# A change to a kernel

A Trainium2 kernel in raw Bass. Each change is traced through the code before it is run; then its result is given, and at the end why.

## The inputs

From the reference program:

~~~python
kernel_name = 'mk_prb_d1_jaxref_r4_01b6f6'
~~~

The reference program's inputs, by name, type and shape:

~~~text
L0_attn_X: float32 [8, 1024, 256]
L0_attn_W_Q: float32 [8, 256, 32]
L0_attn_W_K: float32 [8, 256, 32]
L0_attn_W_V: float32 [8, 256, 32]
L0_attn_W_G: float32 [256, 256]
L0_attn_W_O: float32 [256, 256]
L0_attn_gn_weight: float32 [256]
L0_attn_gn_bias: float32 [256]
L0_ffn_w_gate: float32 [704, 256]
L0_ffn_w_up: float32 [704, 256]
L0_ffn_w_down: float32 [256, 704]
~~~

## The kernel

This version passes the check below. Parts that the changes do not touch are left out, as marked.

~~~python
import math
from contextlib import ExitStack
import numpy as np
import concourse.bass as bass
from concourse import mybir
F32 = mybir.dt.float32
F16 = mybir.dt.float16
BF16 = mybir.dt.bfloat16
F32R = mybir.dt.float32r
ALU = mybir.AluOpType
ACT = mybir.ActivationFunctionType
AX_X = mybir.AxisListType.X
P = 128
B, S, D = 8, 1024, 256
H, HD = 8, 32
G = 2
HG = H // G
F = 704
GW = 256
CHUNKS = S // P
TILES = B * CHUNKS
KD = D // P
KF = -(-F // P)
FL = F - (KF - 1) * P
NW = 2 * F // P
BLOCK = 16
SLOTS = 8
RING = 8
EPS = 1e-5
SCALE_BASE = 128
GROW = 2.0**22 * 16 / 15
LEAST = 2.0**22 * (1 + 2.0**-7)
DOWN = 1 - 2.0**-23
SIX = 6.0 - 2.0**-20
ORDER = [*range(HG), *(HG + (r - 1) % HG for r in range(HG))]
def tables():
# ... lines 37 to 49 left out
    causal = np.tile((np.arange(P)[None, :] >= np.arange(P)[:, None])[:, None, :], (1, G, 1))
    by_head = np.eye(P) - np.kron(np.eye(HG), np.full((HD, HD), 1.0 / HD))
    return dict(cos=by_chunk(cos), sin=by_chunk(sin), causal=causal.reshape(P, G * P), ident=np.eye(P), by_head=by_head)
def block_kernel(nc, x, xT, w_qkvg_d, w_o, gn_d, w_gu_d, w_down_d, cos_d, sin_d, causal_d, ident_d, by_head_d, out):
    x_t = x.rearrange("b s d -> (b s) d")
    out_t = out.rearrange("b s d -> (b s) d")
    with ExitStack() as ctx:
        def sb(name, shape, dt=F32):
            return ctx.enter_context(nc.sbuf_tensor(name, shape, dt))
        def sem(name):
            return ctx.enter_context(nc.semaphore(name))
        w_qkvg = sb("w_qkvg", [P, 8, D])
        w_out = sb("w_out", [P, KD, D])
        w_out_hi = sb("w_out_hi", [P, KD, D], F32R)
        w_out_lo = sb("w_out_lo", [P, KD, D], F32R)
        w_qkvg_hi = sb("w_qkvg_hi", [P, KD, 4 * D], F32R)
        w_qkvg_lo = sb("w_qkvg_lo", [P, KD, 4 * D], F32R)
        w_gu_hi = sb("w_gu_hi", [P, KD, 2 * F], F32R)
        w_gu_lo = sb("w_gu_lo", [P, KD, 2 * F], F32R)
        w_dn_hi = sb("w_dn_hi", [P, KF, D], F32R)
        w_dn_lo = sb("w_dn_lo", [P, KF, D], F32R)
        w_sum = sb("w_sum", [P, 8])
        w_mean = sb("w_mean", [P, 8])
        gn = sb("gn", [P, 2, D])
# ... lines 74 to 85 left out
        NBW = (NW * D + KD * F) // BLOCK
# ... lines 87 to 90 left out
        x_in = sb("x_in", [P, SLOTS, D])
# ... lines 92 to 126 left out
        zT_hi = sb("zT_hi", [P, KD, P], F32R)
# ... lines 128 to 138 left out
        hq = sb("hq", [P, KF * P])
        hT_hi = sb("hT_hi", [P, KF, P], F32R)
        hT_lo = sb("hT_lo", [P, KF - 1, P], F32R)
        y_out = sb("y_out", [P, 2, D])
        bank0 = ctx.enter_context(nc.psum_tensor("bank0", [P, 512], F32))
        bank1 = ctx.enter_context(nc.psum_tensor("bank1", [P, 512], F32))
        quad = ctx.enter_context(nc.psum_tensor("quad", [P, HG + 1, 512], F32))
        bank7 = ctx.enter_context(nc.psum_tensor("bank7", [P, 512], F32))
        bank = [bank0[:, :], bank1[:, :]] + [quad[:, r, :] for r in range(HG + 1)] + [bank7[:, :]]
# ... lines 148 to 154 left out
        b_y = bank[7][:, 0:D]
        b_zT = bank[7][:, D:2 * D]
        b_hT = [bank[2], bank[3]]
        b_out = bank[6][:, 0:D]
        ident_landed = sem("ident_landed")
        by_head_landed = sem("by_head_landed")
        qkvg_landed = sem("qkvg_landed")
# ... lines 162 to 186 left out
        wo_high = sem("wo_high")
        wo_low = sem("wo_low")
# ... lines 189 to 191 left out
        stored = sem("stored")
        x_peak = sem("x_peak")
        masked0 = sem("masked0")
        h_inverted = sem("h_inverted")
        summed = sem("summed")
        rope_sin = sem("rope_sin")
        xT_low = sem("xT_low")
        rope_cos = sem("rope_cos")
        x_stats = sem("x_stats")
# ... lines 201 to 251 left out
        out_ready = sem("out_ready")
# ... lines 253 to 267 left out
        down_l1 = sem("down_l1")
# ... lines 269 to 271 left out
        def exists(t):
            return 0 <= t < TILES
        def kept(t):
            return t % CHUNKS < CHUNKS - 1
        def kept_upto(t):
            return t // CHUNKS * (CHUNKS - 1) + min(t % CHUNKS + 1, CHUNKS - 1)
        def later(t):
            return t % CHUNKS > 0
        def later_upto(t):
            return t // CHUNKS * (CHUNKS - 1) + t % CHUNKS
        def blocks(ap):
            return ap.rearrange("p (b k) -> p b k", k=BLOCK)
        def heads(ap):
            return ap.rearrange("p (h d) -> p h d", d=HD)
        def quarter(r):
            return slice(r * HD, (r + 1) * HD)
        def place(g, r):
            return quarter((r + g) % HG)
        def pairs(ap):
            return ap.rearrange("p (n t) -> p n t", t=2)
        def pieces(ap):
            return ap.rearrange("p (b c) -> p b c", c=GW)
        def tiles(ap):
            return ap.rearrange("p (k c) -> p k c", c=P)
        def spread(ap, k=BLOCK):
            return ap.unsqueeze(2).broadcast_to([P, ap.shape[1], k])
        def bounds(n):
            return PARTS[n], slice(PARTS[n].start // BLOCK, PARTS[n].stop // BLOCK)
        def weight_group(m):
            n, k = divmod(m, 2)
            if n < GU_PARTS:
                cols = GU_COLS[n]
                return w_gu_hi[:, k, cols], w_gu_lo[:, k, cols], lambda b: b[:, 0:cols.stop - cols.start]
            a, z = ((0, 4), (4, KF))[k]
            cols = slice((n - GU_PARTS) * P, (n - GU_PARTS + 1) * P)
            return w_dn_hi[:, a:z, cols], w_dn_lo[:, a:z, cols], lambda b: tiles(b[:, 0:(z - a) * P])
        block = ctx.enter_context(nc.Block())
        @block.sync
        def _(sp):
            def load(t):
                if t >= SLOTS:
                    sp.wait_ge(summed, t - SLOTS + 1)
                if t >= 2:
                    sp.wait_ge(loaded[t % 2], 16 * (t // 2))
                sp.dma_start(x_in[:, t % SLOTS, :], x_t[t * P:(t + 1) * P, :]).then_inc(loaded[t % 2], 16)
            def load_turned(t):
                if t >= SLOTS:
                    sp.wait_ge(x_low, t - SLOTS + 1)
                if t >= 2:
                    sp.wait_ge(xT_loaded[t % 2], 16 * (t // 2))
                sp.dma_start(xT_in[:, t % SLOTS], xT[t]).then_inc(xT_loaded[t % 2], 16)
            def store(t):
                sp.wait_ge(summed, t + 1)
                if t >= 1:
                    sp.wait_ge(stored, 16 * t)
                sp.dma_start(out_t[t * P:(t + 1) * P, :], y_out[:, t % 2, :]).then_inc(stored, 16)
            def load_gate_up(n):
                first, last = PARTS[n].start // D, PARTS[n].stop // D
                sp.dma_start(raw[:, PARTS[n]].rearrange("p (j d) -> p j d", d=D),
                             w_gu_d[:, first:last, :]).then_inc(w_landed[n], 16)
            load(0)
            load_gate_up(0)
            sp.dma_start(by_head[:], by_head_d).then_inc(by_head_landed, 16)
            load_gate_up(1)
            load(1)
            sp.dma_start(w_qkvg[:], w_qkvg_d).then_inc(qkvg_landed, 16)
            load_turned(0)
            load_gate_up(2)
            sp.dma_start(cos[:, 0, :], cos_d[:, 0, :]).then_inc(tables_landed[0], 16)
            sp.dma_start(sin[:, 0, :], sin_d[:, 0, :]).then_inc(tables_landed[0], 16)
            load_turned(1)
            load(2)
            sp.dma_start(causal[:], causal_d).then_inc(mask_landed, 16)
            for k in range(2):
                sp.dma_start(gn[:, k, :], gn_d[k:k + 1, :].broadcast_to([P, D])).then_inc(gn_landed, 16)
            for r in range(KD):
                sp.dma_start(raw[:, PARTS[GU_PARTS + r]], w_down_d[:, r, :]).then_inc(w_landed[GU_PARTS + r], 16)
            sp.dma_start(w_out[:], w_o).then_inc(wo_landed, 16)
            load(3)
            load_turned(2)
            load(4)
            sp.dma_start(cos[:, 1:, :], cos_d[:, 1:, :]).then_inc(tables_landed[1], 16)
            sp.dma_start(sin[:, 1:, :], sin_d[:, 1:, :]).then_inc(tables_landed[1], 16)
            for t in range(5, AHEAD):
                load(t)
            for t in range(3, AHEAD):
                load_turned(t)
            for t in range(TILES):
                if t + AHEAD < TILES:
                    load_turned(t + AHEAD)
                    load(t + AHEAD)
                store(t)
            sp.wait_ge(stored, 16 * TILES)
        @block.gpsimd
        def _(pool):
            pool.memset(power[:], -0.5).then_inc(cleared, 1)
            pool.memset(moments[:], 1.0).then_inc(cleared, 1)
            pool.wait_ge(cleared, 2)
            def step(i):
                if exists(i - 1):
                    t = i - 1
                    pool.wait_ge(h_peak, t + 1)
# ... lines 374 to 382 left out
                if exists(i):
                    t = i
                    pool.wait_ge(rope_cos, t + 1)
                    if t >= 1:
                        pool.wait_ge(kv_ready, kept_upto(t - 1))
                    pool.tensor_tensor(qk[:], qk_cos[:], qk_sin[:], ALU.add).then_inc(rope_add, 1)
                    if i == 0:
                        size(4)
                        divide(4)
                    if i == 1:
                        out_low_parts()
                if exists(i + 1):
                    t = i + 1
                    pool.wait_ge(x_inverted, t + 1)
                    pool.tensor_tensor(blocks(x_quot[:]), blocks(xn[:, t % 2, :]), spread(x_inv[:]), ALU.mult).then_inc(x_divided, 1)
# ... lines 398 to 400 left out
                if exists(i - 1) or exists(i + 2):
# ... lines 402 to 404 left out
                    if exists(t + 3):
                        pool.wait_ge(x_moments, t + 4)
                    pool.tensor_scalar(var_eps[:], moments[:, 1:], EPS, None, ALU.add).then_inc(var_ready, 1)
                    pool.wait_ge(var_ready, t + 4)
                    pool.tensor_tensor(rstd[:, (t + 3) % RING, 0:1 + H], var_eps[:], power[:], ALU.pow).then_inc(rstd_ready, 1)
# ... lines 410 to 426 left out
                if exists(i - 1):
                    t = i - 1
                    pool.wait_ge(y_scaled, t + 1)
                    pool.tensor_tensor(z[:], y_part[:], gate_gn[:, t % 2, 1, :], ALU.add).then_inc(z_ready, 1)
                if exists(i) and exists(i + 1):
                    t = i
# ... lines 433 to 436 left out
            def drain():
                t = TILES - 1
                pool.wait_ge(h_peak, t + 1)
                pool.tensor_scalar(h_scale[:], h_max[:], 1.0 / 6.0, 1e-12, ALU.mult, ALU.max).then_inc(h_scaled, 1)
                pool.wait_ge(h_inverted, t + 1)
                pool.tensor_tensor(blocks(h_quot[:]), blocks(h[:]), spread(h_inv[:]), ALU.mult).then_inc(h_divided, 1)
                pool.wait_ge(gate_silu, t + 1)
                pool.tensor_tensor(gate_gn[:, t % 2, :, :], gate[:].unsqueeze(1).broadcast_to([P, 2, D]), gn[:], ALU.mult).then_inc(gate_scaled, 1)
                pool.wait_ge(y_var, t + 1)
                pool.tensor_scalar(var_eps[:], moments[:, 1:], EPS, None, ALU.add).then_inc(var_ready, 1)
                pool.wait_ge(var_ready, t + 4)
                pool.tensor_tensor(rstd[:, (t + 3) % RING, 0:1 + H], var_eps[:], power[:], ALU.pow).then_inc(rstd_ready, 1)
                pool.wait_ge(rstd_ready, t + 4)
                pool.tensor_tensor(heads(y_gain[:]), heads(gate_gn[:, t % 2, 0, :]), spread(rstd[:, (t + 3) % RING, 1:1 + H], HD), ALU.mult).then_inc(gain_ready, 1)
                pool.wait_ge(y_scaled, t + 1)
                pool.tensor_tensor(z[:], y_part[:], gate_gn[:, t % 2, 1, :], ALU.add).then_inc(z_ready, 1)
            def mean_qkvg(c):
                half = slice(4 * c, 4 * c + 4)
                pool.wait_ge(qkvg_summed, 4 * (c + 1))
                pool.tensor_scalar(w_mean[:, half], w_sum[:, half], -1.0 / D, None, ALU.mult).then_inc(qkvg_mean, 1)
            def centre_qkvg():
                pool.wait_ge(qkvg_mean, 2)
                for j in range(4, 8):
                    pool.tensor_scalar(w_qkvg[:, j, :], w_qkvg[:, j, :], w_mean[:, j:j + 1], None,
                                       ALU.add).then_inc(qkvg_centred[1], 1)
            def size(n):
                cols, at = bounds(n)
                pool.wait_ge(w_scaled[n], 1)
                pool.tensor_scalar(w_scale[:, at], w_max[:, at], 1.0 / 6.0, 1e-12, ALU.mult, ALU.max).then_inc(w_sized, 1)
            def divide(n):
                cols, at = bounds(n)
                pool.wait_ge(w_scaled[n], 3)
                pool.tensor_tensor(blocks(raw[:, cols]), blocks(raw[:, cols]), spread(w_inv[:, at]), ALU.mult).then_inc(w_divided[n], 1)
            def out_low_parts():
                pool.wait_ge(wo_high, 1)
                pool.tensor_tensor(w_out_lo[:], w_out[:], w_out_hi[:].bitcast(F32), ALU.subtract).then_inc(wo_low, 1)
            for i in range(FIRST, 0):
                step(i)
            size(3)
# ... lines 476 to 480 left out
        def _(dve):
            def largest(n):
                cols, at = bounds(n)
                dve.wait_ge(w_landed[n], 16)
                dve.tensor_reduce(w_max[:, at], blocks(raw[:, cols]), AX_X, ALU.max,
                                  apply_absolute_value=True).then_inc(w_scaled[n], 1)
            def invert(n):
                cols, at = bounds(n)
                dve.wait_ge(w_scaled[n], 1)
                dve.reciprocal(w_rec[:, at], w_max[:, at]).then_inc(w_scaled[n], 1)
                dve.wait_ge(w_scaled[n], 2)
                dve.tensor_scalar(w_inv[:, at], w_rec[:, at], SIX, 1e12, ALU.mult, ALU.min).then_inc(w_scaled[n], 1)
            def divide(n):
                cols, at = bounds(n)
                dve.wait_ge(w_scaled[n], 3)
                dve.tensor_tensor(blocks(raw[:, cols]), blocks(raw[:, cols]), spread(w_inv[:, at]), ALU.mult).then_inc(w_divided[n], 1)
            def round_off(n):
                cols, at = bounds(n)
                dve.wait_ge(w_abs, n + 1)
                dve.scalar_tensor_tensor(raw[:, cols], w_magic[:, cols], LEAST, raw[:, cols],
                                         ALU.max, ALU.subtract).then_inc(w_rounded[n], 1)
                dve.wait_ge(w_rounded[n], 1)
                dve.scalar_tensor_tensor(w_grid[:, cols], w_magic[:, cols], LEAST, raw[:, cols],
                                         ALU.max, ALU.subtract).then_inc(w_rounded[n], 1)
                dve.wait_ge(w_rounded[n], 2)
                dve.wait_ge(w_sized, n + 1)
                dve.tensor_tensor(blocks(raw[:, cols]), blocks(w_grid[:, cols]), spread(w_scale[:, at]),
                                  ALU.mult).then_inc(w_rounded[n], 1)
            def low_difference(*groups):
                for m in groups:
                    hi, lo, shaped = weight_group(m)
                    dve.wait_ge(w_high, m + 1)
                    dve.tensor_tensor(lo, shaped(bank[HIGH_BANK[m]]), hi.bitcast(F32), ALU.subtract).then_inc(w_low[m], 1)
            def step(i):
                if exists(i + 1):
# ... lines 516 to 525 left out
                if exists(i - 3):
                    t = i - 3
                    dve.wait_ge(out_ready, t + 1)
                    if t >= 2:
                        dve.wait_ge(stored, 16 * (t - 1))
                    dve.tensor_tensor(y_out[:, t % 2, :], b_out, x_in[:, t % SLOTS, :], ALU.add).then_inc(summed, 1)
                if exists(i):
                    t = i
                    dve.wait_ge(qk_ready, t + 1)
# ... lines 535 to 538 left out
                    dve.wait_ge(xT_high, t + 1)
                    dve.tensor_tensor(xqT_lo[:], tiles(b_xT[:, 0:D]), xqT_hi[:].bitcast(F32), ALU.subtract).then_inc(xT_low, 1)
                    if t <= 1:
                        dve.wait_ge(tables_landed[t], 32)
# ... lines 543 to 655 left out
                    dve.tensor_tensor(probs[:, 2:4, :], quad[:, 2:4, 0:G * P], mask, ALU.mult).then_inc(masked1, 1)
            def residual(t):
                dve.wait_ge(out_ready, t + 1)
                dve.wait_ge(stored, 16 * (t - 1))
                dve.tensor_tensor(y_out[:, t % 2, :], b_out, x_in[:, t % SLOTS, :], ALU.add).then_inc(summed, 1)
            def h_low_part0(t):
                dve.wait_ge(hT_high0, t + 1)
                dve.tensor_tensor(hT_lo[:, 0:3, :], tiles(b_hT[0][:, 0:3 * P]), hT_hi[:, 0:3, :].bitcast(F32),
                                  ALU.subtract).then_inc(hT_low0, 1)
            def h_low_part1(t):
                dve.wait_ge(hT_high1, t + 1)
                dve.tensor_tensor(hT_hi[FL:P, 5, :], b_hT[1][FL:P, 2 * P:3 * P], hT_hi[FL:P, 5, :].bitcast(F32),
                                  ALU.subtract).then_inc(hT_low2, 1)
                dve.tensor_tensor(hT_lo[:, 3:5, :], tiles(b_hT[1][:, 0:2 * P]), hT_hi[:, 3:5, :].bitcast(F32),
                                  ALU.subtract).then_inc(hT_low1, 1)
            def z_low_part(t):
                dve.wait_ge(z_high, t + 1)
                dve.tensor_tensor(zT_lo[:], tiles(b_zT), zT_hi[:].bitcast(F32), ALU.subtract).then_inc(z_low, 1)
            def drain():
                t = TILES - 1
                dve.tensor_tensor(probs[:, 0:2, :], quad[:, 0:2, 0:G * P], mask, ALU.mult).then_inc(masked0, 1)
                z_low_part(t - 1)
                residual(t - 2)
                dve.wait_ge(h_abs, t + 1)
                dve.scalar_tensor_tensor(h_diff[:], h_magic[:], LEAST, h_quot[:], ALU.max, ALU.subtract).then_inc(h_diffed, 1)
                h_low_part0(t - 1)
                dve.wait_ge(squared, t + 1)
                dve.tensor_reduce(moments[:, 2:], heads(y_sq[:]), AX_X, ALU.add).then_inc(y_var, 1)
                h_low_part1(t - 1)
                dve.wait_ge(h_diffed, t + 1)
                dve.scalar_tensor_tensor(h_grid[:], h_magic[:], LEAST, h_diff[:], ALU.max, ALU.subtract).then_inc(h_gridded, 1)
                dve.wait_ge(h_gridded, t + 1)
                dve.tensor_tensor(blocks(hq[:, 0:F]), blocks(h_grid[:]), spread(h_scale[:]), ALU.mult).then_inc(h_quant, 1)
                dve.wait_ge(gain_ready, t + 1)
                dve.tensor_tensor(y_part[:], b_y[:, 0:D], y_gain[:], ALU.mult).then_inc(y_scaled, 1)
                residual(t - 1)
                h_low_part0(t)
                h_low_part1(t)
                z_low_part(t)
                residual(t)
# ... lines 696 to 700 left out
            drain()
        @block.scalar
        def _(act):
            def step(i):
                if exists(i):
                    t = i
                    if i == 2:
                        low_part(9)
                        clear_low_half()
                    act.wait_ge(x_turned, t + 1)
                    act.activation(xqT_hi[:], tiles(b_xT[:, 0:D]), ACT.Copy).then_inc(xT_high, 1)
                    if i == 0:
                        low_part(2, 3)
                        high_part(4, 5)
                        qkvg_high_part(2)
# ... lines 716 to 718 left out
                if exists(i - 2):
                    t = i - 2
                    act.wait_ge(z_turned, t + 1)
                    act.activation(zT_hi[:], tiles(b_zT), ACT.Copy).then_inc(z_high, 1)
                    act.wait_ge(h0_turned, t + 1)
                    act.activation(hT_hi[:, 0:3, :], tiles(b_hT[0][:, 0:3 * P]), ACT.Copy).then_inc(hT_high0, 1)
                    act.wait_ge(h1_turned, t + 1)
                    act.activation(hT_hi[:, 3:6, :], tiles(b_hT[1][:, 0:3 * P]), ACT.Copy).then_inc(hT_high1, 1)
                if exists(i - 1):
                    t = i - 1
                    act.wait_ge(yT_ready, t + 1)
                    act.activation(tiles(yT[:]), quad[:, 2:4, 0:P], ACT.Copy).then_inc(yT_copy, 1)
                    act.wait_ge(h_divided, t + 1)
                    act.activation(h_magic[:], h_quot[:], ACT.Abs, scale=GROW).then_inc(h_abs, 1)
# ... lines 733 to 795 left out
            def z_high_part(t):
                act.wait_ge(z_turned, t + 1)
                act.activation(zT_hi[:], tiles(b_zT), ACT.Copy).then_inc(z_high, 1)
            def h_high_part0(t):
                act.wait_ge(h0_turned, t + 1)
                act.activation(hT_hi[:, 0:3, :], tiles(b_hT[0][:, 0:3 * P]), ACT.Copy).then_inc(hT_high0, 1)
            def h_high_part1(t):
                act.wait_ge(h1_turned, t + 1)
                act.activation(hT_hi[:, 3:6, :], tiles(b_hT[1][:, 0:3 * P]), ACT.Copy).then_inc(hT_high1, 1)
            def drain():
                t = TILES - 1
                z_high_part(t - 1)
                act.wait_ge(h_divided, t + 1)
                act.activation(h_magic[:], h_quot[:], ACT.Abs, scale=GROW).then_inc(h_abs, 1)
                act.wait_ge(yT_ready, t + 1)
                act.activation(tiles(yT[:]), quad[:, 2:4, 0:P], ACT.Copy).then_inc(yT_copy, 1)
                h_high_part0(t - 1)
                act.wait_ge(y_ready, t + 1)
                act.activation(y_sq[:], b_y[:, 0:D], ACT.Square, scale=HD ** -0.5).then_inc(squared, 1)
                h_high_part1(t - 1)
                act.wait_ge(h_quant, t + 1)
                act.activation(hq[:, F:], hq[:, F - FL:F], ACT.Copy).then_inc(h_twice, 1)
                h_high_part0(t)
                h_high_part1(t)
                z_high_part(t)
            def magnitude(n):
                act.wait_ge(w_divided[n], 1)
                act.activation(w_magic[:, PARTS[n]], raw[:, PARTS[n]], ACT.Abs, scale=GROW).then_inc(w_abs, 1)
            def double(n):
                last = slice(PARTS[n].stop - FL, PARTS[n].stop)
                act.wait_ge(w_rounded[n], 3)
                act.activation(w_last[:, n - GU_PARTS, :].rearrange("p (a k) -> p a k", k=FL),
                               raw[:, last].unsqueeze(1).broadcast_to([P, 2, FL]), ACT.Copy).then_inc(w_doubled, 1)
            def high_part(*groups):
                for m in groups:
                    hi, lo, shaped = weight_group(m)
                    act.wait_ge(w_turned, m + 1)
                    act.activation(hi, shaped(bank[HIGH_BANK[m]]), ACT.Copy).then_inc(w_high, 1)
            def low_part(*groups):
                for m in groups:
                    hi, lo, shaped = weight_group(m)
                    act.wait_ge(w_rest, RESTS.index(m) + 1)
                    act.activation(lo, shaped(bank[LOW_BANK[m]]), ACT.Copy).then_inc(w_low[m], 1)
            def clear_low_half():
                for m in (2 * GU_PARTS + 1, 2 * GU_PARTS + 3):
                    act.wait_ge(w_low[m], 1)
                act.activation(w_dn_lo[FL:P, KF - 1, :], w_dn_hi[FL:P, KF - 1, :].bitcast(F32), ACT.Copy,
                               scale=0.0).then_inc(w_cleared, 1)
            def total_qkvg(c):
                act.wait_ge(qkvg_landed, 16)
                for j in range(4 * c, 4 * c + 4):
                    act.activation(w_qkvg[:, j, :], w_qkvg[:, j, :], ACT.Copy,
                                   accum_out=w_sum[:, j:j + 1]).then_inc(qkvg_summed, 1)
            def centre_qkvg():
                act.wait_ge(qkvg_mean, 1)
                for j in range(4):
                    act.activation(w_qkvg[:, j, :], w_qkvg[:, j, :], ACT.Identity, bias=w_mean[:, j:j + 1],
                                   scale=1.0).then_inc(qkvg_centred[0], 1)
            def qkvg_high_part(*groups):
                for m in groups:
                    c, k = divmod(m, KD)
                    act.wait_ge(qkvg_turned, m + 1)
                    act.activation(w_qkvg_hi[:, k, c * 2 * D:(c + 1) * 2 * D], bank[CENTRE_BANK[m]],
                                   ACT.Copy).then_inc(qkvg_high, 1)
            def qkvg_low_part(*groups):
                for m in groups:
                    c, k = divmod(m, KD)
                    act.wait_ge(qkvg_rest, m + 1)
                    act.activation(w_qkvg_lo[:, k, c * 2 * D:(c + 1) * 2 * D], bank[CENTRE_LOW_BANK[m]],
                                   ACT.Copy).then_inc(qkvg_low, 1)
            def out_high_parts():
                act.wait_ge(wo_landed, 16)
                act.activation(w_out_hi[:], w_out[:], ACT.Copy).then_inc(wo_high, 1)
            def load_functions():
                act.wait_ge(cleared, 2)
                act.activation(scratch[:], power[:], ACT.Silu)
            def negate():
                act.wait_ge(ident_landed, 16)
                act.activation(ident_neg[:], ident[:], ACT.Copy, scale=-1.0).then_inc(negated, 1)
            act.dma_start(ident[:], ident_d).then_inc(ident_landed, 16)
            load_functions()
# ... lines 877 to 884 left out
        def _(pe):
            def product(out, hi, lo, w_hi, w_lo, k, start=False, stop=False):
                pe.matmul(out, hi[:, k], w_hi[:, k], start=start, stop=False)
                pe.matmul(out, hi[:, k], w_lo[:, k], start=False, stop=False)
                return pe.matmul(out, lo[:, k], w_hi[:, k], start=False, stop=stop)
            def step(i):
# ... lines 891 to 960 left out
                if exists(i - 2):
# ... lines 962 to 966 left out
                    pe.wait_ge(hT_high0, t + 1)
                    if t >= 1:
                        pe.wait_ge(summed, t)
                    for k in range(3):
                        pe.matmul(b_out, hT_hi[:, k], w_dn_hi[:, k], start=k == 0, stop=False)
                        ins = pe.matmul(b_out, hT_hi[:, k], w_dn_lo[:, k], start=False, stop=False)
                    ins.then_inc(down_h0, 1)
                if exists(i):
                    t = i
# ... lines 976 to 1037 left out
                if exists(i - 2):
                    t = i - 2
                    pe.wait_ge(hT_high1, t + 1)
                    for k in range(3, 5):
                        pe.matmul(b_out, hT_hi[:, k], w_dn_hi[:, k], start=False, stop=False)
                        ins = pe.matmul(b_out, hT_hi[:, k], w_dn_lo[:, k], start=False, stop=False)
                    ins.then_inc(down_h1, 1)
                    pe.wait_ge(hT_low1, t + 1)
                    for k in range(3, 5):
                        pe.matmul(b_out, hT_lo[:, k], w_dn_hi[:, k], start=False, stop=False)
                    pe.matmul(b_out, hT_hi[:, 5], w_dn_hi[:, 5], start=False, stop=False)
                    pe.matmul(b_out, hT_hi[:, 5], w_dn_lo[:, 5], start=False, stop=False).then_inc(down_l1, 1)
                    pe.wait_ge(hT_low0, t + 1)
                    for k in range(3):
                        ins = pe.matmul(b_out, hT_lo[:, k], w_dn_hi[:, k], start=False, stop=False)
                    ins.then_inc(down_l0, 1)
                    if t == 0:
                        pe.wait_ge(wo_low, 1)
                    for k in range(KD):
                        pe.matmul(b_out, zT_hi[:, k], w_out_hi[:, k], start=False, stop=False)
                        ins = pe.matmul(b_out, zT_hi[:, k], w_out_lo[:, k], start=False, stop=False)
                    ins.then_inc(out_high, 1)
                if exists(i):
                    t = i
# ... lines 1062 to 1072 left out
            def turn_z(t):
                pe.wait_ge(z_ready, t + 1)
                for k in range(KD):
                    ins = pe.transpose(b_zT[:, k * P:(k + 1) * P], z[:, k * P:(k + 1) * P], ident[:])
                ins.then_inc(z_turned, 1)
            def turn_h(t):
                for j in range(3):
                    ins = pe.transpose(b_hT[0][:, j * P:(j + 1) * P], hq[:, j * P:(j + 1) * P], ident[:])
                ins.then_inc(h0_turned, 1)
                for j in range(3):
                    ins = pe.transpose(b_hT[1][:, j * P:(j + 1) * P], hq[:, (3 + j) * P:(4 + j) * P], ident[:])
                ins.then_inc(h1_turned, 1)
            def down_first(t):
                pe.wait_ge(hT_high0, t + 1)
                pe.wait_ge(summed, t)
                for k in range(3):
                    pe.matmul(b_out, hT_hi[:, k], w_dn_hi[:, k], start=k == 0, stop=False)
                    ins = pe.matmul(b_out, hT_hi[:, k], w_dn_lo[:, k], start=False, stop=False)
                ins.then_inc(down_h0, 1)
            def down_rest(t):
                pe.wait_ge(hT_high1, t + 1)
                for k in range(3, 5):
                    pe.matmul(b_out, hT_hi[:, k], w_dn_hi[:, k], start=False, stop=False)
                    ins = pe.matmul(b_out, hT_hi[:, k], w_dn_lo[:, k], start=False, stop=False)
                ins.then_inc(down_h1, 1)
                pe.wait_ge(hT_low1, t + 1)
                for k in range(3, 5):
                    pe.matmul(b_out, hT_lo[:, k], w_dn_hi[:, k], start=False, stop=False)
                pe.matmul(b_out, hT_hi[:, 5], w_dn_hi[:, 5], start=False, stop=False)
                pe.matmul(b_out, hT_hi[:, 5], w_dn_lo[:, 5], start=False, stop=False).then_inc(down_l1, 1)
                pe.wait_ge(hT_low0, t + 1)
                for k in range(3):
                    ins = pe.matmul(b_out, hT_lo[:, k], w_dn_hi[:, k], start=False, stop=False)
                ins.then_inc(down_l0, 1)
            def project_out(t):
                pe.wait_ge(z_high, t + 1)
                for k in range(KD):
                    pe.matmul(b_out, zT_hi[:, k], w_out_hi[:, k], start=False, stop=False)
                    ins = pe.matmul(b_out, zT_hi[:, k], w_out_lo[:, k], start=False, stop=False)
                ins.then_inc(out_high, 1)
                pe.wait_ge(z_low, t + 1)
                for k in range(KD):
                    ins = pe.matmul(b_out, zT_lo[:, k], w_out_hi[:, k], start=False, stop=k == KD - 1)
                ins.then_inc(out_ready, 1)
            def drain():
                t = TILES - 1
                for k in range(KD):
                    ins = pe.matmul(b_out, zT_lo[:, k], w_out_hi[:, k], start=False, stop=k == KD - 1)
                ins.then_inc(out_ready, 1)
                turn_z(t - 1)
                pe.wait_ge(masked1, t + 1)
                for g in range(G):
                    for r in range(HG):
                        rows = place(g, r)
                        ins = pe.matmul(b_yT[g][quarter(r), :], state[rows, g * HD:(g + 1) * HD], qT[rows, g, :], start=True, stop=False)
                ins.then_inc(st_ready, 1)
                pe.wait_ge(masked0, t + 1)
                for g in range(G):
                    for r in range(HG):
                        head = (g * HG + r) * HD
                        ins = pe.matmul(b_yT[g][quarter(r), :], val[:, head:head + HD], probs[:, (r + g) % HG, g * P:(g + 1) * P],
                                        start=False, stop=True)
                ins.then_inc(yT_ready, 1)
                turn_h(t - 1)
                pe.wait_ge(yT_copy, t + 1)
                pe.wait_ge(z_low, t)
                for g in range(G):
                    ins = pe.transpose(b_y[:, g * P:(g + 1) * P], yT[:, g * P:(g + 1) * P], ident[:])
                ins.then_inc(y_ready, 1)
                down_first(t - 1)
                down_rest(t - 1)
                project_out(t - 1)
                pe.wait_ge(h_twice, t + 1)
                turn_h(t)
                down_first(t)
                turn_z(t)
                down_rest(t)
                project_out(t)
            def sources(m):
                n, k = divmod(m, 2)
                first = PARTS[n].start
                if n < GU_PARTS:
                    return [raw[:, t * D + k * P:t * D + (k + 1) * P] for t in range(first // D, PARTS[n].stop // D)]
                if k == 0:
                    return [raw[:, first + j * P:first + (j + 1) * P] for j in range(4)]
                return [raw[:, first + 4 * P:first + 5 * P], w_last[:, n - GU_PARTS, :]]
# ... lines 1159 to 1172 left out
            def turn_rest(*groups):
                for m in groups:
                    hi, lo, shaped = weight_group(m)
                    b = bank[LOW_BANK[m]]
                    pe.wait_ge(w_high, m + 1)
                    if m == 2:
                        pe.wait_ge(qkvg_high, 2)
                    if m == 3:
                        pe.wait_ge(qkvg_low, 1)
                    for j, src in enumerate(sources(m)):
                        pe.matmul(b[:, j * P:(j + 1) * P], src, ident[:], start=j == 0, stop=False, is_transpose=True)
                    pe.matmul(shaped(b), ident_neg[:], hi, start=False, stop=True).then_inc(w_rest, 1)
# ... lines 1185 to 1224 left out
AHEAD = 7
FIRST, LAST = -4, 66
GU_COLS = [slice(0, 2 * (F - 2 * GW)), slice(2 * (F - 2 * GW), 2 * (F - GW)), slice(2 * (F - GW), 2 * F)]
GU_PARTS = len(GU_COLS)
PARTS = ([slice(c.start // P * D, c.stop // P * D) for c in GU_COLS]
         + [slice(NW * D + r * F, NW * D + (r + 1) * F) for r in range(KD)])
HIGH_BANK = [6, 7, 6, 7, 6, 7, 6, 7, 6, 6]
LOW_BANK = [4, 0, 2, 3, 6, 7, 6, 7, 6, 6]
CENTRE_BANK = [1, 2, 5, 5]
CENTRE_LOW_BANK = [3, 5, 5, 5]
RESTS = [0, 1, 2, 3, 6, 7, 8, 9]
def layouts(x, w_q, w_k, w_v, w_g, w_o, gn_w, gn_b, w_gate, w_up, w_down):
    rows = lambda w: w.reshape(-1, P, w.shape[-1]).transpose(1, 0, 2)
    heads = lambda w: w.transpose(0, 2, 1).reshape(D, D)
    w_q, w_k = w_q[ORDER], w_k[ORDER]
    w_gu = [w[c * GW:min((c + 1) * GW, F)] for c in (2, 1, 0) for w in (w_gate, w_up)]
    return dict(x=x, xT=x.reshape(TILES, P, KD, P).transpose(0, 3, 2, 1),
                w_qkvg=rows(np.concatenate([heads(w_q), heads(w_k), heads(w_v), w_g.T], 0)), w_o=rows(w_o),
                gn=np.stack([gn_w, gn_b]), w_gu=rows(np.concatenate(w_gu, 0)), w_down=rows(w_down))
_INS = ["L0_attn_X", "L0_attn_W_Q", "L0_attn_W_K", "L0_attn_W_V", "L0_attn_W_G", "L0_attn_W_O",
        "L0_attn_gn_weight", "L0_attn_gn_bias", "L0_ffn_w_gate", "L0_ffn_w_up", "L0_ffn_w_down"]
def kernel(**inputs):
# ... lines 1247 to 1256 left out
    for name, a in arrays.items():
        args.append(nc.dram_tensor(name, a.shape, _mybir.dt.from_np(a.dtype), kind="ExternalInput").ap())
    args.append(nc.dram_tensor("out_0_dram", (B, S, D), _mybir.dt.float32, kind="ExternalOutput").ap())
# ... lines 1260 to 1263 left out
~~~

## The check

Each version is built for the chip and then run in the instruction-level simulator with its race detector on. The run must end, and the outputs must be finite and agree with the reference within bounds. A version can fail by a data race, a semaphore race, a deadlock, NaN or inf, wrong values, a read of memory that it has not written, or a refusal by the build. The simulator fills memory that was never written with NaN and refuses most reads of bytes that still belong to an earlier tile.

## Change 1, to the kernel above

~~~diff
--- before.py
+++ after.py
@@ -60,14 +60,14 @@
             return ctx.enter_context(nc.semaphore(name))
         w_qkvg = sb("w_qkvg", [P, 8, D])
         w_out = sb("w_out", [P, KD, D])
-        w_out_hi = sb("w_out_hi", [P, KD, D], F32R)
-        w_out_lo = sb("w_out_lo", [P, KD, D], F32R)
+        w_out_both = sb("w_out_both", [P, KD, 2, D], F32R)
+        w_out_hi, w_out_lo = w_out_both[:, :, 0, :], w_out_both[:, :, 1, :]
         w_qkvg_hi = sb("w_qkvg_hi", [P, KD, 4 * D], F32R)
         w_qkvg_lo = sb("w_qkvg_lo", [P, KD, 4 * D], F32R)
         w_gu_hi = sb("w_gu_hi", [P, KD, 2 * F], F32R)
         w_gu_lo = sb("w_gu_lo", [P, KD, 2 * F], F32R)
-        w_dn_hi = sb("w_dn_hi", [P, KF, D], F32R)
-        w_dn_lo = sb("w_dn_lo", [P, KF, D], F32R)
+        w_dn_both = sb("w_dn_both", [P, KF, 2, D], F32R)
+        w_dn_hi, w_dn_lo = w_dn_both[:, :, 0, :], w_dn_both[:, :, 1, :]
         w_sum = sb("w_sum", [P, 8])
         w_mean = sb("w_mean", [P, 8])
         gn = sb("gn", [P, 2, D])
@@ -139,6 +139,8 @@
         hq = sb("hq", [P, KF * P])
         hT_hi = sb("hT_hi", [P, KF, P], F32R)
         hT_lo = sb("hT_lo", [P, KF - 1, P], F32R)
+        y_half = sb("y_half", [P, 2, D])
+        y_low = sb("y_low", [P, 2, D])
         y_out = sb("y_out", [P, 2, D])
         bank0 = ctx.enter_context(nc.psum_tensor("bank0", [P, 512], F32))
         bank1 = ctx.enter_context(nc.psum_tensor("bank1", [P, 512], F32))
@@ -155,7 +157,8 @@
         b_y = bank[7][:, 0:D]
         b_zT = bank[7][:, D:2 * D]
         b_hT = [bank[2], bank[3]]
-        b_out = bank[6][:, 0:D]
+        b_out2 = bank[6][:]
+        b_out, b_out_lo = bank[6][:, 0:D], bank[6][:, D:2 * D]
         ident_landed = sem("ident_landed")
         by_head_landed = sem("by_head_landed")
         qkvg_landed = sem("qkvg_landed")
@@ -194,6 +197,8 @@
         masked0 = sem("masked0")
         h_inverted = sem("h_inverted")
         summed = sem("summed")
+        halved = sem("halved")
+        added = sem("added")
         rope_sin = sem("rope_sin")
         xT_low = sem("xT_low")
         rope_cos = sem("rope_cos")
@@ -321,7 +326,7 @@
                     sp.wait_ge(xT_loaded[t % 2], 16 * (t // 2))
                 sp.dma_start(xT_in[:, t % SLOTS], xT[t]).then_inc(xT_loaded[t % 2], 16)
             def store(t):
-                sp.wait_ge(summed, t + 1)
+                sp.wait_ge(added, t + 1)
                 if t >= 1:
                     sp.wait_ge(stored, 16 * t)
                 sp.dma_start(out_t[t * P:(t + 1) * P, :], y_out[:, t % 2, :]).then_inc(stored, 16)
@@ -367,6 +372,12 @@
             pool.memset(power[:], -0.5).then_inc(cleared, 1)
             pool.memset(moments[:], 1.0).then_inc(cleared, 1)
             pool.wait_ge(cleared, 2)
+            def residual(t):
+                pool.wait_ge(summed, t + 1)
+                pool.wait_ge(halved, t + 1)
+                if t >= 2:
+                    pool.wait_ge(stored, 16 * (t - 1))
+                pool.tensor_tensor(y_out[:, t % 2, :], y_half[:, t % 2, :], y_low[:, t % 2, :], ALU.add).then_inc(added, 1)
             def step(i):
                 if exists(i - 1):
                     t = i - 1
@@ -391,6 +402,8 @@
                         divide(4)
                     if i == 1:
                         out_low_parts()
+                if exists(i - 3):
+                    residual(i - 3)
                 if exists(i + 1):
                     t = i + 1
                     pool.wait_ge(x_inverted, t + 1)
@@ -442,6 +455,7 @@
                 pool.tensor_tensor(blocks(h_quot[:]), blocks(h[:]), spread(h_inv[:]), ALU.mult).then_inc(h_divided, 1)
                 pool.wait_ge(gate_silu, t + 1)
                 pool.tensor_tensor(gate_gn[:, t % 2, :, :], gate[:].unsqueeze(1).broadcast_to([P, 2, D]), gn[:], ALU.mult).then_inc(gate_scaled, 1)
+                residual(t - 2)
                 pool.wait_ge(y_var, t + 1)
                 pool.tensor_scalar(var_eps[:], moments[:, 1:], EPS, None, ALU.add).then_inc(var_ready, 1)
                 pool.wait_ge(var_ready, t + 4)
@@ -450,6 +464,8 @@
                 pool.tensor_tensor(heads(y_gain[:]), heads(gate_gn[:, t % 2, 0, :]), spread(rstd[:, (t + 3) % RING, 1:1 + H], HD), ALU.mult).then_inc(gain_ready, 1)
                 pool.wait_ge(y_scaled, t + 1)
                 pool.tensor_tensor(z[:], y_part[:], gate_gn[:, t % 2, 1, :], ALU.add).then_inc(z_ready, 1)
+                residual(t - 1)
+                residual(t)
             def mean_qkvg(c):
                 half = slice(4 * c, 4 * c + 4)
                 pool.wait_ge(qkvg_summed, 4 * (c + 1))
@@ -469,7 +485,7 @@
                 pool.tensor_tensor(blocks(raw[:, cols]), blocks(raw[:, cols]), spread(w_inv[:, at]), ALU.mult).then_inc(w_divided[n], 1)
             def out_low_parts():
                 pool.wait_ge(wo_high, 1)
-                pool.tensor_tensor(w_out_lo[:], w_out[:], w_out_hi[:].bitcast(F32), ALU.subtract).then_inc(wo_low, 1)
+                pool.tensor_tensor(w_out_lo, w_out[:], w_out_hi.bitcast(F32), ALU.subtract).then_inc(wo_low, 1)
             for i in range(FIRST, 0):
                 step(i)
             size(3)
@@ -527,8 +543,8 @@
                     t = i - 3
                     dve.wait_ge(out_ready, t + 1)
                     if t >= 2:
-                        dve.wait_ge(stored, 16 * (t - 1))
-                    dve.tensor_tensor(y_out[:, t % 2, :], b_out, x_in[:, t % SLOTS, :], ALU.add).then_inc(summed, 1)
+                        dve.wait_ge(added, t - 1)
+                    dve.tensor_tensor(y_half[:, t % 2, :], b_out, x_in[:, t % SLOTS, :], ALU.add).then_inc(summed, 1)
                 if exists(i):
                     t = i
                     dve.wait_ge(qk_ready, t + 1)
@@ -656,8 +672,8 @@
                     dve.tensor_tensor(probs[:, 2:4, :], quad[:, 2:4, 0:G * P], mask, ALU.mult).then_inc(masked1, 1)
             def residual(t):
                 dve.wait_ge(out_ready, t + 1)
-                dve.wait_ge(stored, 16 * (t - 1))
-                dve.tensor_tensor(y_out[:, t % 2, :], b_out, x_in[:, t % SLOTS, :], ALU.add).then_inc(summed, 1)
+                dve.wait_ge(added, t - 1)
+                dve.tensor_tensor(y_half[:, t % 2, :], b_out, x_in[:, t % SLOTS, :], ALU.add).then_inc(summed, 1)
             def h_low_part0(t):
                 dve.wait_ge(hT_high0, t + 1)
                 dve.tensor_tensor(hT_lo[:, 0:3, :], tiles(b_hT[0][:, 0:3 * P]), hT_hi[:, 0:3, :].bitcast(F32),
@@ -701,6 +717,11 @@
             drain()
         @block.scalar
         def _(act):
+            def second_half(t):
+                act.wait_ge(out_ready, t + 1)
+                if t >= 2:
+                    act.wait_ge(added, t - 1)
+                act.activation(y_low[:, t % 2, :], b_out_lo, ACT.Copy).then_inc(halved, 1)
             def step(i):
                 if exists(i):
                     t = i
@@ -709,6 +730,8 @@
                         clear_low_half()
                     act.wait_ge(x_turned, t + 1)
                     act.activation(xqT_hi[:], tiles(b_xT[:, 0:D]), ACT.Copy).then_inc(xT_high, 1)
+                    if exists(i - 3):
+                        second_half(i - 3)
                     if i == 0:
                         low_part(2, 3)
                         high_part(4, 5)
@@ -804,6 +827,7 @@
                 act.activation(hT_hi[:, 3:6, :], tiles(b_hT[1][:, 0:3 * P]), ACT.Copy).then_inc(hT_high1, 1)
             def drain():
                 t = TILES - 1
+                second_half(t - 2)
                 z_high_part(t - 1)
                 act.wait_ge(h_divided, t + 1)
                 act.activation(h_magic[:], h_quot[:], ACT.Abs, scale=GROW).then_inc(h_abs, 1)
@@ -815,9 +839,11 @@
                 h_high_part1(t - 1)
                 act.wait_ge(h_quant, t + 1)
                 act.activation(hq[:, F:], hq[:, F - FL:F], ACT.Copy).then_inc(h_twice, 1)
+                second_half(t - 1)
                 h_high_part0(t)
                 h_high_part1(t)
                 z_high_part(t)
+                second_half(t)
             def magnitude(n):
                 act.wait_ge(w_divided[n], 1)
                 act.activation(w_magic[:, PARTS[n]], raw[:, PARTS[n]], ACT.Abs, scale=GROW).then_inc(w_abs, 1)
@@ -865,7 +891,7 @@
                                    ACT.Copy).then_inc(qkvg_low, 1)
             def out_high_parts():
                 act.wait_ge(wo_landed, 16)
-                act.activation(w_out_hi[:], w_out[:], ACT.Copy).then_inc(wo_high, 1)
+                act.activation(w_out_hi, w_out[:], ACT.Copy).then_inc(wo_high, 1)
             def load_functions():
                 act.wait_ge(cleared, 2)
                 act.activation(scratch[:], power[:], ACT.Silu)
@@ -967,9 +993,9 @@
                     pe.wait_ge(hT_high0, t + 1)
                     if t >= 1:
                         pe.wait_ge(summed, t)
+                        pe.wait_ge(halved, t)
                     for k in range(3):
-                        pe.matmul(b_out, hT_hi[:, k], w_dn_hi[:, k], start=k == 0, stop=False)
-                        ins = pe.matmul(b_out, hT_hi[:, k], w_dn_lo[:, k], start=False, stop=False)
+                        ins = pe.matmul(b_out2, hT_hi[:, k], w_dn_both[:, k], start=k == 0, stop=False)
                     ins.then_inc(down_h0, 1)
                 if exists(i):
                     t = i
@@ -1039,14 +1065,12 @@
                     t = i - 2
                     pe.wait_ge(hT_high1, t + 1)
                     for k in range(3, 5):
-                        pe.matmul(b_out, hT_hi[:, k], w_dn_hi[:, k], start=False, stop=False)
-                        ins = pe.matmul(b_out, hT_hi[:, k], w_dn_lo[:, k], start=False, stop=False)
+                        ins = pe.matmul(b_out2, hT_hi[:, k], w_dn_both[:, k], start=False, stop=False)
                     ins.then_inc(down_h1, 1)
                     pe.wait_ge(hT_low1, t + 1)
                     for k in range(3, 5):
                         pe.matmul(b_out, hT_lo[:, k], w_dn_hi[:, k], start=False, stop=False)
-                    pe.matmul(b_out, hT_hi[:, 5], w_dn_hi[:, 5], start=False, stop=False)
-                    pe.matmul(b_out, hT_hi[:, 5], w_dn_lo[:, 5], start=False, stop=False).then_inc(down_l1, 1)
+                    pe.matmul(b_out2, hT_hi[:, 5], w_dn_both[:, 5], start=False, stop=False).then_inc(down_l1, 1)
                     pe.wait_ge(hT_low0, t + 1)
                     for k in range(3):
                         ins = pe.matmul(b_out, hT_lo[:, k], w_dn_hi[:, k], start=False, stop=False)
@@ -1054,8 +1078,7 @@
                     if t == 0:
                         pe.wait_ge(wo_low, 1)
                     for k in range(KD):
-                        pe.matmul(b_out, zT_hi[:, k], w_out_hi[:, k], start=False, stop=False)
-                        ins = pe.matmul(b_out, zT_hi[:, k], w_out_lo[:, k], start=False, stop=False)
+                        ins = pe.matmul(b_out2, zT_hi[:, k], w_out_both[:, k], start=False, stop=False)
                     ins.then_inc(out_high, 1)
                 if exists(i):
                     t = i
@@ -1085,21 +1108,19 @@
             def down_first(t):
                 pe.wait_ge(hT_high0, t + 1)
                 pe.wait_ge(summed, t)
+                pe.wait_ge(halved, t)
                 for k in range(3):
-                    pe.matmul(b_out, hT_hi[:, k], w_dn_hi[:, k], start=k == 0, stop=False)
-                    ins = pe.matmul(b_out, hT_hi[:, k], w_dn_lo[:, k], start=False, stop=False)
+                    ins = pe.matmul(b_out2, hT_hi[:, k], w_dn_both[:, k], start=k == 0, stop=False)
                 ins.then_inc(down_h0, 1)
             def down_rest(t):
                 pe.wait_ge(hT_high1, t + 1)
                 for k in range(3, 5):
-                    pe.matmul(b_out, hT_hi[:, k], w_dn_hi[:, k], start=False, stop=False)
-                    ins = pe.matmul(b_out, hT_hi[:, k], w_dn_lo[:, k], start=False, stop=False)
+                    ins = pe.matmul(b_out2, hT_hi[:, k], w_dn_both[:, k], start=False, stop=False)
                 ins.then_inc(down_h1, 1)
                 pe.wait_ge(hT_low1, t + 1)
                 for k in range(3, 5):
                     pe.matmul(b_out, hT_lo[:, k], w_dn_hi[:, k], start=False, stop=False)
-                pe.matmul(b_out, hT_hi[:, 5], w_dn_hi[:, 5], start=False, stop=False)
-                pe.matmul(b_out, hT_hi[:, 5], w_dn_lo[:, 5], start=False, stop=False).then_inc(down_l1, 1)
+                pe.matmul(b_out2, hT_hi[:, 5], w_dn_both[:, 5], start=False, stop=False).then_inc(down_l1, 1)
                 pe.wait_ge(hT_low0, t + 1)
                 for k in range(3):
                     ins = pe.matmul(b_out, hT_lo[:, k], w_dn_hi[:, k], start=False, stop=False)
@@ -1107,8 +1128,7 @@
             def project_out(t):
                 pe.wait_ge(z_high, t + 1)
                 for k in range(KD):
-                    pe.matmul(b_out, zT_hi[:, k], w_out_hi[:, k], start=False, stop=False)
-                    ins = pe.matmul(b_out, zT_hi[:, k], w_out_lo[:, k], start=False, stop=False)
+                    ins = pe.matmul(b_out2, zT_hi[:, k], w_out_both[:, k], start=False, stop=False)
                 ins.then_inc(out_high, 1)
                 pe.wait_ge(z_low, t + 1)
                 for k in range(KD):
~~~

### Trace

1. Hunks, in order.
 - `w_out_hi/lo` and `w_dn_hi/lo` become views of `w_out_both` [P,2,2,256] and `w_dn_both` [P,6,2,256], F32R.
 - New SBUF `y_half`, `y_low`, [P,2,256] F32 each.
 - `b_out2` = all 512 columns of bank 6; `b_out_lo` = its columns 256:512.
 - New semaphores `halved` and `added`.
 - SP `store` waits `added` in place of `summed`.
 - Pool gains `residual(t)` in `step` (t = i-3) and three calls in `drain`.
 - Pool `out_low_parts` and ACT `out_high_parts` drop `[:]` on the views.
 - DVE writes `y_half` and waits `added` in place of `stored`.
 - ACT gains `second_half(t)` in `step` and three calls in `drain`.
 - PE merges hi/lo matmul pairs into one 512-column matmul and waits `halved` before each new tile.

2. Weight layout. `w_dn_both[:, k]` is 2*256 contiguous elements, hi then lo. `weight_group` slices `w_dn_hi[:, a:z, cols]`, now with a step of 512 between k instead of 256: still partition dim plus two free dims. The same elements get the same writers: `high_part`, `low_part` and `clear_low_half`. For `w_out`, `wo_high` then `wo_low` write both halves, and PE keeps `if t == 0: pe.wait_ge(wo_low, 1)`. The old code read both lo parts at the same places, so no operand is read earlier than before. Space grows by y_half + y_low = 4 KiB per partition; the total cannot be formed because buffers are left out.

3. Is the matmul legal? 512 output columns of F32 are 2048 bytes, exactly bank 6. The Trainium skill's tensor-engine page allows a moving operand of 128×512. K is 128 on both operands. Output is [P,512] against a moving [P,2,256]: equal counts; how the builder compares the shapes is not on the page.

4. Arithmetic. Columns 0:256 collect hT_hi·w_dn_hi (k=0..5), hT_lo·w_dn_hi (k=0..4), zT_hi·w_out_hi and zT_lo·w_out_hi. Columns 256:512 collect hT_hi·w_dn_lo and zT_hi·w_out_lo. `y_half` is the first half plus x, `y_low` the second, and Pool adds them. That is the old sum. For k=5, rows 64:128 of `w_dn_lo` are cleared with `scale=0.0` as before. The first matmul has `start=k == 0` over all 512 columns, so every column is overwritten at each tile and accumulated afterwards.
 Is the missing `stop=True` over columns 256:512 a fault? The PSUM page of the Trainium skill says `last_mm` has no observable effect and a synchronised mid-group read is allowed. No value changes. Whether left-out views use columns 256:512 of bank 6 is not printed (lines 148 to 154).

5. Prologue use of bank 6. Groups 8 and 9 use it through `HIGH_BANK` and `LOW_BANK`. The first down matmul reads weights made from those groups; its exact waits are in lines 962 to 966, left out, and the operands it needs are unchanged.

6. Semaphore counts and buffer reuse. DVE at t=2 waits `added` ≥ 1, so Pool residual(0) has read `y_half[0]`. At t=30 the wait is 29, residual(28), slot 0. At t=63 it is 62, residual(61), slot 1. ACT uses the same count for `y_low`. Pool waits `summed` and `halved` ≥ t+1, then `stored` ≥ 16*(t-1), which is store(t-2) of that `y_out` slot. SP stores after `added` ≥ t+1 and serialises `stored`. The change adds no reader of x_in, so `load` waiting on `summed` remains right. Each new semaphore has one incrementing engine with monotone thresholds.

7. Does it hang? The step calls cover t=0..60 for ACT (i=3..63), and the drains cover 61, 62, 63. The Pool and DVE loops end where their drains begin, with the same three tiles. In drain, PE issues out_ready for tile 61 first; ACT second_half(61) needs `added` ≥ 60, from Pool residual(59) in step 62. Tile 62: ACT reaches it after `h_twice`; PE finishes project_out(62) before waiting for `h_twice`, and the inputs hT_hi, zT_hi and their lows come from earlier ACT and DVE calls. PE down_first(63) waits `halved` ≥ 63, issued by ACT before h_high_part0(63). Tile 63: `added` ≥ 62 comes from residual(61), which Pool issues before its `y_var` wait. No cycle is visible. In step, PE's out_ready block is left out, but ACT's next printed waits there (z_turned, h0_turned of i-2) follow the drain's order.

8. PE overwriting bank 6: `pe.wait_ge(summed, t)` and `pe.wait_ge(halved, t)` cover both readers of the previous tile before `start=True`. That write-after-read is closed.

9. The two readers against each other. DVE: `dve.wait_ge(out_ready, t + 1)`, then `dve.tensor_tensor(y_half..., b_out, x_in...)`. ACT: `act.wait_ge(out_ready, t + 1)`, then `act.activation(y_low..., b_out_lo, ACT.Copy)`. Both read bank 6 on all 128 partitions, at disjoint columns. Does anything order them?
 The PSUM page of the Trainium skill states that ScalarE read with VectorE read on one bank × quadrant raises `PSUM_COLLISION`, disjoint columns included, and must be guarded by bank.
 The printed ACT/DVE bank pairs in this kernel are chained: `z_low_part` waits `z_high`, `h_low_part0` waits `hT_high0`, `xqT_lo` waits `xT_high`, and PE waits `z_low` before putting `b_y` into bank 7.

10. Tile by tile. Tile 61 in drain: second_half(61) precedes z_high_part(62) on ACT; DVE's z_low_part(62) waits `z_high` before residual(61). The `z_high` increment comes from a later ACT instruction on a strict FIFO, so this pair is ordered.
 Tile 62: ACT reads after h_twice; DVE reads after `y_part`, which waits `gain_ready`. Neither waits on `halved` or `summed` of this tile.
 Tile 63: ACT does z_high_part(63), then second_half(63). DVE does z_low_part(63), then residual(63). PE issues out_ready 64 only after `z_low` ≥ 64. Both engines are then idle at the same wait, and the same increment releases both. `added` ≥ 62 is already reached or releases both alike. No edge exists between them.
 Tile 0 at i=3: DVE and ACT again wait on out_ready ≥ 1 alone, with ACT also behind x_turned. No printed line makes one wait for the other.

11. Pool's new add reads and writes only SBUF, so its operands are legal. `y_low` and `y_half` are completely written before it by the two waits.

12. Weighing. Layout, values, counts, reuse and liveness close. What remains is the unordered ScalarE and VectorE reads of bank 6, possible from tile 0 and released together at tile 63 at the latest. Such a bank conflict counts as a race in the check. The doubt is whether the detector flags two reads. Forecast: a race on PSUM bank 6.

Verdict before the run: it fails with a data race (chance of passing: 32 in 100).

### Result

The version failed with a data race.

~~~text
PsumBankConflict: PSUM bank conflict (core 0): Activation READ(quad) and the earlier DVE READ(quad) both use PSUM bank 6, partitions 0-31, and nothing orders them: the earlier instruction is DVE instruction #117 and engine Activation is only synchronized with DVE instructions through #109.
Prior Instruction I-2816 : DVE TensorTensor wait:S[out_ready]>=1 out=[dt.float32@y_half_set:[[512, 128], [1, 256]]] in=[dt.float32@quad_set+2048:[[2560, 128], [1, 256]], dt.float32@x_in_set:[[2048, 128], [1, 256]]] op=AluOpType.add  update:S[summed]++1
Current Instruction I-6227 : ACT Activation wait:S[out_ready]>=1 out=[dt.float32@y_low_set:[[512, 128], [1, 256]]] in=[dt.float32@quad_set+2304:[[2560, 128], [1, 256]], 0, 1, 0] func=ActivationFunctionType.Copy  update:S[halved]++1
~~~

## Trying a fix

Steps 9 and 10 found this fault: I-2816 (DVE #117, `summed`) and I-6227 (ACT, `halved`) share bank 6. DVE must wait `halved`. The reverse wait would deadlock drain: `second_half(t - 2)` precedes `z_high_part(t - 1)`, which DVE awaits before `residual(t - 2)`.

~~~diff
--- before.py
+++ after.py
@@ -543,4 +543,5 @@
                     t = i - 3
                     dve.wait_ge(out_ready, t + 1)
+                    dve.wait_ge(halved, t + 1)
                     if t >= 2:
                         dve.wait_ge(added, t - 1)
@@ -673,4 +674,5 @@
             def residual(t):
                 dve.wait_ge(out_ready, t + 1)
+                dve.wait_ge(halved, t + 1)
                 dve.wait_ge(added, t - 1)
                 dve.tensor_tensor(y_half[:, t % 2, :], b_out, x_in[:, t % SLOTS, :], ALU.add).then_inc(summed, 1)
~~~

Both DVE residual sites now follow ACT's read of the same tile. The risk is a cycle through ACT's earlier `x_turned` wait. At tile 0 ACT depended on DVE only through #109, before #117, and the printed drain order has no cycle; later steps likely match, though lines are left out. The missing `stop=True` over columns 256:512 could also hide a refusal. Passing is likely. Chance of passing: 83 in 100.

The patched version passed the check.

The run confirms that the patched waits cure the race and that no deadlock or refusal followed; the patched version was not run on a chip. It gives up the overlap of the two reads. Now `summed` implies `halved`, so the separate `halved` waits of PE and Pool could go. "DVE must wait" is too strong for `drain`: ACT could wait on `summed` there if `second_half(t - 2)` stood after `z_high_part(t - 1)`. Whether `step` allows that order too rests on left-out lines, and neither of these two variants was run.

## Why change 1 failed

The rule that decides the case is the bank rule of step 9: two engines may not access one bank and quadrant unordered, even with two reads at disjoint columns. Before the change, DVE's add in `step` and in `residual` was the only printed reader of `b_out`, so `summed` was protection enough. On a chip, reads that overlap in time would raise `PSUM_COLLISION`, and the colliding readers would mostly get wrong data.

The trace in hindsight. The forecast was right. Step 9 decided it by setting the two waits on `out_ready` beside the bank rule; step 10 found the tile 0 pair that the message names.

Step 5 is not exact: `HIGH_BANK` also puts groups 0, 2, 4 and 6 into bank 6, and `LOW_BANK` lists groups 4 and 6 there, though `RESTS` leaves group 4 out. The first down matmul (k = 0) reads weights from groups 6 and 8, while group 9 holds k = 4 and 5, which are read later. This does not touch the verdict. Step 7's loop ends, step 4's other uses of bank 6 and step 5's waits rested partly on left-out lines.

The result settles step 12's doubt: the checker does flag two reads. The patched version keeps the 512-column matmuls, the `w_dn_both` views and the missing `stop=True` over columns 256:512, so those doubts of steps 3 and 4 are settled for the build and the simulator.

To carry over. When a change lets two engines access the same 32-partition quadrant of one PSUM bank, even only to read it, check for a chain of waits, direct or through other instructions, from one access to the other: a shared wait on the producing matmul does not order two readers, and disjoint columns do not help.
